# A change to a kernel

A Trainium2 kernel in raw Bass. Each change is traced through the code before it is run; then its result is given, and at the end why.

## The inputs

From the reference program:

~~~python
kernel_name = 'mk_adaln_attn_ffn_d1_seqx_r2_f6b2fd'
~~~

The reference program's inputs, by name, type and shape:

~~~text
x: float32 [8, 512, 512]
itok_B_0_30: int32 [8]
condB_zX: float32 [8]
condB_zY: float32 [8]
condB_zR: float32 [8]
L0_cond_weights: float32 [32, 512, 512]
L0_attn_time_maa_k: float32 [1, 1, 512]
L0_attn_time_maa_v: float32 [1, 1, 512]
L0_attn_time_maa_r: float32 [1, 1, 512]
L0_attn_time_maa_g: float32 [1, 1, 512]
L0_attn_time_decay: float32 [16, 1]
L0_attn_time_faaaa: float32 [16, 1]
L0_attn_Wr: float32 [512, 512]
L0_attn_Wk: float32 [512, 512]
L0_attn_Wv: float32 [512, 512]
L0_attn_Wg: float32 [512, 512]
L0_attn_Wo: float32 [512, 512]
L0_attn_ln_w: float32 [512]
L0_attn_ln_b: float32 [512]
L0_ffn_Wr: float32 [512, 8]
L0_ffn_br: float32 [8]
L0_ffn_W1: float32 [8, 512, 512]
L0_ffn_b1: float32 [8, 512]
L0_ffn_W2: float32 [8, 512, 512]
L0_ffn_b2: float32 [8, 512]
~~~

## The kernel

This version passes the check below. Parts that the changes do not touch are left out, as marked.

~~~python
from contextlib import ExitStack
import numpy as np
import concourse.bass as bass
from concourse import mybir
F32 = mybir.dt.float32
F32R = mybir.dt.float32r
I32 = mybir.dt.int32
ACT = mybir.ActivationFunctionType
ALU = mybir.AluOpType
AX = mybir.AxisListType
P = 128
B, T, D = 8, 512, 512
KT = D // P
H, N = 16, 32
G = P // N
E = 8
CAP = B * T // E
EW = D + 4
META_GATE, META_TOKEN = D, D + 1
TRASH_ROWS = 2 * CAP
# ... lines 21 to 27 stand in the diff
C_EOFF = C_PRI + E
C_TOK = C_EOFF + E
C_TRASH = C_TOK + KT
CW = C_TRASH + 2 * KT
def shape_constants():
# ... lines 33 to 36 left out
    parts = [p == q, p < q, p // N == q // N, np.maximum(q - p - 1, 0), q > p, q + 0 * p,
             P - 1 - p, one * (E - np.arange(E)), one * (CAP * np.arange(E)), B * T + KT * p + r,
             B * T + KT * p + r + 1, B * T + CAP + KT * p + r + 1]
# ... lines 40 to 42 left out
class Step:
    def __init__(self, reg, off):
        self.reg, self.off = reg, off
    def __sub__(self, k):
        return Step(self.reg, self.off - k)
    def __add__(self, k):
        return Step(self.reg, self.off + k)
    def at(self, per, k):
        return self.reg * per + (self.off * per + k)
    def exists(self):
        return not isinstance(self.reg, int) or 0 <= self.reg + self.off < B
    def index(self):
        return self.reg + self.off
def wait(eng, sem, value):
    if isinstance(value, int) and value <= 0:
        return
    eng.wait_ge(sem, value)
def build(nc, x, subj, zxyr, wcond, maa, wproj, wo, decay_heads, decay_rows, bonus, ln_wb, router_w,
# ... lines 61 to 63 left out
    with ctx:
        def sb(name, shape, dt=F32):
            return ctx.enter_context(nc.sbuf_tensor(name, shape, dt))
        def sb_a(name, shape, dt=F32):
            return attention_memory.enter_context(nc.sbuf_tensor(name, shape, dt))
        def sb_e(name, shape, dt=F32):
            return experts_memory.enter_context(nc.sbuf_tensor(name, shape, dt))
        def sem(name):
            return ctx.enter_context(nc.semaphore(name))
# ... lines 73 to 78 left out
        maa_sb = sb("maa_sb", [P, 4, KT])
# ... lines 80 to 84 left out
        zs = sb("zs", [P, 3, B])
        zq = sb("zq", [P, 2, B])
        rw_sb = sb("rw_sb", [P, KT, E])
        rb_sb = sb("rb_sb", [P, E])
        subj_sb = sb("subj_sb", [1, B], I32)
# ... lines 90 to 93 left out
        trash = sb("trash", [P, KT])
        slot_i = sb("slot_i", [P, KT], I32)
        b1_sb = sb("b1_sb", [P, E, KT])
# ... lines 97 to 126 stand in the diff
        rows_sb = sb_e("rows_sb", [P, 2, KT * EW])
        w_hi = sb_e("w_hi", [P, 2, 2, KT, D], F32R)
        w_lo = sb_e("w_lo", [P, 2, 2, KT, D], F32R)
        xt_hi = sb_e("xt_hi", [P, KT, CAP], F32R)
        xt_lo = sb_e("xt_lo", [P, KT, CAP], F32R)
        ht = sb_e("ht", [P, KT, CAP])
        ht_hi = sb_e("ht_hi", [P, KT, CAP], F32R)
        ht_lo = sb_e("ht_lo", [P, KT, CAP], F32R)
        res = sb_e("res", [P, 2, KT, D])
        b2_sb = sb_e("b2_sb", [P, 2, D])
        experts_memory.close()
        bank = [ctx.enter_context(nc.psum_tensor(f"bank{i}", [P, 512], F32)) for i in range(8)]
        LOW, HIGH = bank[:4], bank[4:]
# ... lines 140 to 145 left out
        s_xw = sem("s_xw")
        s_wp = [sem(f"s_wp{i}") for i in range(5)]
# ... lines 148 to 154 left out
        s_cond = sem("s_cond")
# ... lines 156 to 159 left out
        s_log = sem("s_log")
        s_pre = sem("s_pre")
        s_sc = sem("s_sc")
        s_ktr = sem("s_ktr")
        s_kv = sem("s_kv")
# ... lines 165 to 170 stand in the diff
        s_sq = sem("s_sq")
        s_sd = sem("s_sd")
        s_aff = sem("s_aff")
# ... lines 174 to 180 stand in the diff
        s_nrm = sem("s_nrm")
        s_wv = sem("s_wv")
        s_x1 = sem("s_x1")
# ... lines 184 to 188 left out
        s_rbd = sem("s_rbd")
# ... lines 190 to 208 left out
        block = ctx.enter_context(nc.Block())
        N_ZERO = 16 * (E + 2)
        N_TAB = 2 + 2 * H + 3
        n_cst, n_cst2 = 6 * 16, 5 * 16
        def used_wait(eng, b, p, tt):
            if tt < KT - 1:
# ... lines 215 to 220 stand in the diff
            with eng.Fori(0, B - 3) as i:
                body(Step(i, 2))
            for b in range(B - 1, B + 2):
                body(Step(0, b))
        def load_weights(sp, t, e):
            n = t.index() * 2 + e
            sp.dma_start(w_raw[:, e, 0, :, :],
                         w1[bass.ds(n, 1)].rearrange("a (k p) f -> p (a k) f", p=P)).then_inc(s_we[e], 16)
            sp.dma_start(w_raw[:, e, 1, :, :],
                         w2[bass.ds(n, 1)].rearrange("a (k p) f -> p (a k) f", p=P)).then_inc(s_we[e], 16)
        def load_rows(sp, t, e):
            n = t.index() * 2 + e
            sp.dma_start(rows_sb[:, e, :],
                         slots[bass.ds(n * CAP, CAP)].rearrange("(p r) c -> p (r c)", r=KT)).then_inc(s_ein[e], 16)
            sp.dma_start(b2_sb[:, e, :], b2[bass.ds(n, 1)].to_broadcast([P, D])).then_inc(s_ein[e], 16)
        @block.sync
        def _(sp):
# ... lines 238 to 241 left out
            sp.dma_start(bonus_sb[:], bonus.to_broadcast([P, H])).then_inc(s_cst, 16)
            sp.dma_start(maa_sb[:], maa).then_inc(s_cst, 16)
            sp.dma_start(zs[:], zxyr.to_broadcast([P, 3, B])).then_inc(s_cst, 16)
# ... lines 245 to 254 stand in the diff
            sp.dma_start(rb_sb[:], router_b.to_broadcast([P, E])).then_inc(s_cst2, 16)
            sp.dma_start(b1_sb[:], b1).then_inc(s_cst2, 16)
# ... lines 257 to 265 stand in the diff
                    wait(sp, s_lv, (b - 2).at(4, 4))
                    wait(sp, s_lq, (b - 2).at(4, 4))
                    wait(sp, s_store, (b - 2).at(16, 16))
                    sp.dma_start(x1h[:, 1:KT + 1, :],
                                 x[bass.ds((b - 1).index(), 1)].rearrange("a (p r) t -> (a p) r t", r=KT)
                                 ).then_inc(s_resid, 16)
                    sp.wait_ge(s_x1, (b - 1).at(4, 4))
                    sp.dma_start(out[bass.ds((b - 1).index() * T, T)].rearrange("(p r) t -> p r t", r=KT),
                                 x1h[:, 1:KT + 1, :]).then_inc(s_store, 16)
                    for lo, hi in ((1, 113), (113, P)):
                        sp.dma_start(x1h[lo:hi, 0, :], x1h[lo - 1:hi - 1, KT, :]).then_inc(s_halo, 16)
                    for lo, hi in ((0, 112), (112, P - 1)):
# ... lines 278 to 291 stand in the diff
                        load_weights(sp, Step(0, 0), e)
                body(Step(0, b))
            sp.wait_ge(s_scat, 64 * B + N_ZERO)
            for e in range(2):
                load_rows(sp, Step(0, 0), e)
            with sp.Fori(0, E // 2 - 1) as i:
                for e in range(2):
                    sp.wait_ge(s_wlo, Step(i, 0).at(4, 2 * e + 2))
                    load_weights(sp, Step(i, 1), e)
                for e in range(2):
                    sp.wait_ge(s_etr, Step(i, 0).at(8, 4 * e + 4))
                    sp.wait_ge(s_tok, Step(i, 0).at(8, 4 * e + 4))
                    sp.wait_ge(s_b2, Step(i, 0).at(8, 4 * e + 4))
                    load_rows(sp, Step(i, 1), e)
# ... lines 306 to 334 stand in the diff
                        ins.then_inc(s_used, 1)
            def output_product(b):
                pe.wait_ge(s_wp[4], 16)
                pe.wait_ge(s_z, b.at(4, 4))
                for r in range(KT):
                    nxt = b + 1
                    if nxt.exists():
                        pe.wait_ge(s_pev, nxt.at(16, 4 * PR_ + r + 1))
                    else:
# ... lines 344 to 350 stand in the diff
                for k in range(KT):
                    if (b + 2).exists():
                        wait(pe, s_pev, (b + 2).at(16, 4 * PG_ + k + 1))
# ... lines 354 to 359 left out
                    for r in range(KT):
                        last = pe.transpose(HIGH[k][:, r * P:(r + 1) * P], du[:, r, k * P:(k + 1) * P], ident)
                    last.then_inc(s_dtr, 1)
# ... lines 363 to 367 left out
                for k in range(KT):
                    pe.wait_ge(s_dev, b.at(4, k + 1))
                    for r in range(KT):
                        last = pe.matmul(LOW[0][:, r * E:(r + 1) * E], dut[:, k % 2, r * P:(r + 1) * P],
# ... lines 372 to 374 left out
            def prefix(b):
# ... lines 376 to 378 left out
                pe.matmul(LOW[1][:, 0:E], tri, cnt[:], start=True, stop=False, skip_group_check=True)
                pe.matmul(LOW[1][:, E:2 * E], ones[:], cnt[:], start=False, stop=True,
                          skip_group_check=True).then_inc(s_pre, 1)
            def scores(b, c):
                for g in range(KT):
# ... lines 384 to 386 left out
                        pe.wait_ge(s_dev, (b - 2).at(4, g + 1))
                    else:
                        pe.wait_ge(s_pev, b.at(16, 4 * PG_ + g + 1))
# ... lines 390 to 396 stand in the diff
                    wait(pe, s_st, b.at(5, (1, 2)[c - 1]))
                elif (b - 1).exists():
                    pe.wait_ge(s_x1, (b - 1).at(4, 3))
                else:
                    pe.wait_ge(s_pev, b.at(16, 4 * PR_ + 3))
            def k_transpose(b, c):
                bank_of_state(b, c)
                for g in range(KT):
                    last = pe.transpose(LOW[2][:, g * P:(g + 1) * P], kr[:, 0, g, c * P:(c + 1) * P], ident)
                last.then_inc(s_ktr, 1)
            def state_product(b, c):
                pe.wait_ge(s_kdec, b.at(3, c + 1))
                for g in range(KT):
                    last = pe.matmul(LOW[2][:, g * P:(g + 1) * P], kdec[:, g * P:(g + 1) * P],
# ... lines 411 to 421 left out
            def from_state(b, c):
# ... lines 423 to 425 left out
                for g in range(KT):
                    last = pe.matmul(LOW[c % 2][:, g * P:(g + 1) * P], state[:, c % 2, g, :], rdec[:, c % 2, g, :],
                                     start=g == 0, stop=False, skip_group_check=True)
                last.then_inc(s_inter, 1)
            def from_scores(b, c):
                if c == 0:
                    bank_of_y(b, 0)
                for g in range(KT):
                    pe.wait_ge(s_mask, b.at(16, 4 * c + g + 1))
                    for i in range(G):
                        h0 = g * P + i * N
                        last = pe.matmul(LOW[c % 2][i * N:(i + 1) * N, g * P:(g + 1) * P], v_sb[:, c, h0:h0 + N],
# ... lines 438 to 443 left out
            def cond_bank(b, m):
                if m > 0:
                    pe.wait_ge(s_hev, (b + 1).at(4, m))
                elif (b - 1).exists():
                    pe.wait_ge(s_x1, (b - 1).at(4, 4))
                else:
                    pe.wait_ge(s_pev, b.at(16, 4 * PR_ + 4))
            def body(b):
# ... lines 452 to 471 left out
                if b.exists():
                    project(b, PK_, LOW, free_k)
                    project(b, PR_, LOW, free_r)
                if (b - 1).exists():
                    output_product(b - 1)
                if b.exists():
                    project(b, PG_, HIGH, free_g)
                if (b - 2).exists():
                    logits(b - 2)
                if not b.exists():
                    if (b - 2).exists():
# ... lines 483 to 488 stand in the diff
                    if c > 0:
# ... lines 490 to 496 stand in the diff
                        variance(b, c - 1)
                    if c < KT - 1:
# ... lines 499 to 502 left out
            for m in range(KT):
                if m == 0:
                    pe.wait_ge(s_cst, n_cst)
# ... lines 506 to 515 stand in the diff
                for k in range(KT):
                    if not first:
                        pe.wait_ge(s_relu, t.at(16, 8 * (e - 1) + 2 * k + 2))
                    for r in range(KT):
                        last = pe.transpose(LOW[k][:, r * P:(r + 1) * P], rows[:, r, k * P:(k + 1) * P], ident)
                    last.then_inc(s_etr, 1)
            def e_up(t, e):
                pe.wait_ge(s_wlo, t.at(4, 2 * e + 1))
                pe.wait_ge(s_xlo, t.at(8, 4 * e + 4))
                for k in range(KT):
                    for m in range(KT):
                        ins = split_product(LOW[m][:], w_hi[:, e, 0, k, m * P:(m + 1) * P],
# ... lines 528 to 531 left out
            def e_down(t, e, part, first):
                if part == 0:
                    pe.wait_ge(s_wlo, t.at(4, 2 * e + 2))
                for m in (2 * part, 2 * part + 1):
                    pe.wait_ge(s_hlo, t.at(8, 4 * e + m + 1))
                    for r in range(KT):
                        if m == 0 and not first:
                            pe.wait_ge(s_b2, t.at(8, 4 * (e - 1) + r + 1))
                        ins = split_product(HIGH[r][:], ht_hi[:, m, r * P:(r + 1) * P],
# ... lines 541 to 562 left out
        def _(act):
# ... lines 564 to 567 left out
            for h in range(H):
                act.activation(decay[:, h // G, h % G, :], cst[:, C_LAG:C_LAG + P], ACT.Exp,
                               scale=rate_h[:, 1, h:h + 1]).then_inc(s_exp, 1)
            act.activation(kpow[:], rate_h[:, 1, :], ACT.Exp, scale=cst[:, C_TAIL:C_TAIL + 1]).then_inc(s_exp, 1)
            for g in range(KT):
                act.activation(rpow[:, g, :], cst[:, C_Q:C_Q + P], ACT.Exp,
                               scale=rate_p[:, 1, g:g + 1]).then_inc(s_exp, 1)
            act.activation(wpow[:], rate_p[:, 1, :], ACT.Exp, scale=float(P)).then_inc(s_exp, 1)
            def h_evac(b, m, src):
                if m == 0:
                    wait(act, s_mix, (b - 1).at(16, 16))
                act.wait_ge(s_cond, b.at(4, m + 1))
                act.activation(hs[:, m, 1:T + 1], src[:], ACT.Copy).then_inc(s_hev, 1)
            def w_high(t, e, w):
# ... lines 582 to 590 stand in the diff
                    if m == 0:
                        if p == PV_:
# ... lines 593 to 598 stand in the diff
                        act.activation(zt[:, m, :].rearrange("p (r q) -> p r q", r=KT),
                                       banks[m][:].rearrange("p (q r) -> p r q", r=KT), ACT.Gelu).then_inc(s_pev, 1)
                    else:
                        o = v_sb[:, m, :] if p == PV_ else kr[:, p - PK_, m, :]
                        act.activation(o, banks[m][:], ACT.Copy).then_inc(s_pev, 1)
# ... lines 604 to 609 stand in the diff
                act.wait_ge(s_tab, N_TAB)
                act.activation(lq[:, r % 2, :], x1h[:, r + 1, :], ACT.Identity, bias=zq[:, 1, bass.ds(b.index(), 1)],
                               scale=zq[:, 0, bass.ds(b.index(), 1)]).then_inc(s_lq, 1)
            def du_evac(b):
                for k in range(KT):
                    act.wait_ge(s_dtr, b.at(4, k + 1))
                    if k >= 2:
# ... lines 617 to 654 stand in the diff
                    act.wait_ge(s_z, b.at(4, c - 1))
                else:
                    wait(act, s_z, b.at(4, c - 2 + 1))
                act.activation(yc[:, c % 2, :], LOW[c % 2][:], ACT.Copy).then_inc(s_sq, 1)
                wait(act, s_nrm, b.at(8, 2 * c))
                act.activation(sq[:], LOW[c % 2][:], ACT.Square).then_inc(s_sq, 1)
# ... lines 661 to 666 stand in the diff
                    act.activation(y, y, ACT.Identity, bias=lnwb[:, 1, g:g + 1], scale=lnwb[:, 0, g:g + 1]).then_inc(s_aff, 1)
            attention_bodies(act, body)
            def e_evac(t, e):
                for k in range(KT):
                    act.wait_ge(s_etr, t.at(8, 4 * e + k + 1))
                    act.activation(xt_hi[:, k, :], LOW[k][:], ACT.Copy).then_inc(s_xhi, 1)
            def e_relu(t, e, first):
                for m in range(KT):
# ... lines 675 to 680 left out
                    act.activation(ht[:, m, :], LOW[m][:], ACT.Relu, bias=b1_col).then_inc(s_relu, 1)
# ... lines 682 to 701 left out
        def _(dve):
# ... lines 703 to 709 left out
            dve.tensor_scalar(blk_mean[:], blk, 1.0 / N, None, ALU.mult).then_inc(s_init, 1)
            dve.wait_ge(s_exp, 2)
            dve.tensor_scalar(rate_h[:, 1, :], rate_h[:, 0, :], HUGE_RATE, -1.0, ALU.min, ALU.mult).then_inc(s_tab, 1)
            dve.tensor_scalar(rate_p[:, 1, :], rate_p[:, 0, :], HUGE_RATE, -1.0, ALU.min, ALU.mult).then_inc(s_tab, 1)
            for h in range(H):
                d = decay[:, h // G, h % G, :]
                dve.wait_ge(s_exp, 2 + h + 1)
                dve.tensor_tensor(d, d, cst[:, C_GT:C_GT + P], ALU.mult).then_inc(s_tab, 1)
            for h in range(H):
                d = decay[:, h // G, h % G, :]
                dve.wait_ge(s_tab, 2 + h + 1)
                dve.scalar_tensor_tensor(d, ident, bonus_sb[:, h:h + 1], d, ALU.mult, ALU.add).then_inc(s_tab, 1)
            n_tab = N_TAB - 3
            dve.tensor_scalar(zq[:, 0, :], zs[:, 2, :], -1.0, None, ALU.mult).then_inc(s_tab, 1)
# ... lines 724 to 744 stand in the diff
                dve.tensor_tensor(lqr, lqr, y, ALU.mult).then_inc(s_lap, 1)
                dve.wait_ge(s_lap, b.at(20, 5 * r + 3))
                dve.scalar_tensor_tensor(lqr, lhr, zs[:, 0, bass.ds(s, 1)], lqr, ALU.mult, ALU.add).then_inc(s_lap, 1)
                dve.wait_ge(s_lap, b.at(20, 5 * r + 4))
                dve.wait_ge(s_lv, b.at(4, r + 1))
                dve.scalar_tensor_tensor(du[:, r, 0:D], lvr, zs[:, 1, bass.ds(s, 1)], lqr, ALU.mult,
                                         ALU.add).then_inc(s_lap, 1)
            def residual(b):
                dve.wait_ge(s_resid, b.at(16, 16))
                for r in range(KT):
                    dve.wait_ge(s_o, b.at(4, r + 1))
                    dve.tensor_tensor(x1h[:, r + 1, :], LOW[r][:], x1h[:, r + 1, :], ALU.add).then_inc(s_x1, 1)
# ... lines 757 to 760 left out
            def router(b, part):
# ... lines 762 to 769 left out
                mx, cm, se, gate, pn, en, keep, slot = (rs[:, i, :] for i in range(8))
# ... lines 771 to 815 left out
                a = step(dve.tensor_tensor(slot, slot, keep, ALU.mult))
                after(a)
                dve.wait_ge(s_scat, b.at(64, N_ZERO))
                a = step(dve.tensor_tensor(slot_i[:], slot, trash[:], ALU.add))
                assert a == 24
                step(dve.tensor_scalar(du[:, :, META_TOKEN], trash[:], 1.0 - B * T, None, ALU.add))
                after(25)
                step(dve.tensor_scalar(trash[:], trash[:], float(T), None, ALU.add))
                step(dve.tensor_copy(du[:, :, META_GATE], gate))
                for r in range(KT):
                    step(dve.tensor_scalar(du[:, r, 0:D], du[:, r, 0:D], gate[:, r:r + 1], None, ALU.mult))
# ... lines 827 to 839 stand in the diff
                    dve.wait_ge(s_pv, b.at(16, 4 * (c - 1) + i + 1))
                else:
                    wait(dve, s_pv, b.at(16, i - 3))
                dve.tensor_tensor(att[:, i, :], HIGH[i][:], decay[:, i, :, :].rearrange("p h q -> p (h q)"),
                                  ALU.mult).then_inc(s_mask, 1)
            def k_decay(b, c):
                dve.wait_ge(s_ktr, b.at(3, c + 1))
                wait(dve, s_kv, b.at(3, c))
                dve.tensor_tensor(kdec[:].rearrange("p (h n) -> p h n", n=N), LOW[2][:].rearrange("p (h n) -> p h n", n=N),
                                  kpow[:].unsqueeze(2).to_broadcast([P, H, N]), ALU.mult).then_inc(s_kdec, 1)
            def state_step(b, c):
                dve.wait_ge(s_kv, b.at(3, c + 1))
                new = st_new[:] if c else state[:, 1, :, :].rearrange("p g q -> p (g q)")
                if c == 0:
                    wait(dve, s_inter, b.at(3, 0))
                    wait(dve, s_wst, b.at(2, 0))
                dve.tensor_tensor(new.rearrange("p (g q) -> p g q", g=KT), LOW[2][:].rearrange("p (g q) -> p g q", g=KT),
                                  blk.unsqueeze(1).to_broadcast([P, KT, P]), ALU.mult).then_inc(s_st, 1)
                if c:
                    dve.wait_ge(s_st, b.at(5, 2 * c))
                    dve.wait_ge(s_wst, b.at(2, c))
                    dst = state[:, (c + 1) % 2, :, :].rearrange("p g q -> p (g q)")
                    dve.tensor_tensor(dst, st_new[:], st_old[:], ALU.add).then_inc(s_st, 1)
            def w_low(t, e, w):
                dve.wait_ge(s_whi, t.at(4, 2 * e + w + 1))
                dve.tensor_tensor(w_lo[:, e, w, :, :], w_raw[:, e, w, :, :], w_hi[:, e, w, :, :].bitcast(F32),
                                  ALU.subtract).then_inc(s_wlo, 1)
            def divide(b, c):
                dve.wait_ge(s_sd, b.at(4, c + 1))
                dve.reciprocal(sq[:], sq[:]).then_inc(s_nrm, 1)
# ... lines 870 to 925 stand in the diff
                dve.wait_ge(s_ein[e], t.at(32, 32))
                wait(dve, s_add[e], t.at(64, 0))
                dve.tensor_scalar(tok_f[:, e, :], rows[:, :, META_TOKEN], 0.0, None, ALU.is_equal).then_inc(s_tok, 1)
                dve.wait_ge(s_tok, t.at(8, 4 * e + 1))
                dve.tensor_tensor(tok_f[:, e, :], tok_f[:, e, :],
                                  cst[:, C_TRASH + e * KT:C_TRASH + (e + 1) * KT], ALU.mult).then_inc(s_tok, 1)
                dve.tensor_copy(gate_e[:, e, :], rows[:, :, META_GATE]).then_inc(s_tok, 1)
                dve.wait_ge(s_tok, t.at(8, 4 * e + 3))
                dve.scalar_tensor_tensor(tok_i[:, e, :], tok_f[:, e, :], -1.0, rows[:, :, META_TOKEN], ALU.add,
                                         ALU.add).then_inc(s_tok, 1)
# ... lines 936 to 968 left out
            with dve.Fori(0, E // 2 - 2) as i:
                pair(Step(i, 1), False)
            pair(Step(0, E // 2 - 1), True)
        @block.gpsimd
        def _(pool):
# ... lines 974 to 976 left out
            for e in range(2):
                at = B * T + e * CAP
                pool.dma_start(out[at:at + CAP].rearrange("(p r) c -> p r c", r=KT), du[:, :, 0:D]).then_inc(s_scat, 16)
            pool.wait_ge(s_cst2, n_cst2)
# ... lines 981 to 991 stand in the diff
                    wait(pool, s_inter, b.at(3, 0))
                pool.tensor_tensor(rdec[:, c % 2, :, :], kr[:, 1, :, c * P:(c + 1) * P], rpow[:], ALU.mult).then_inc(s_rdec, 1)
            def state_decay(b, c):
                pool.wait_ge(s_st, b.at(5, 2 * c - 1))
                pool.tensor_tensor(st_old[:].rearrange("p (g q) -> p g q", g=KT), state[:, c % 2, :, :],
                                   wpow[:].unsqueeze(2).to_broadcast([P, KT, P]), ALU.mult).then_inc(s_wst, 1)
            def z_product(b, c):
                pool.wait_ge(s_aff, b.at(16, 4 * c + 4))
                pool.wait_ge(s_pev, b.at(16, 16))
                q = P // KT
                z = zt[:].rearrange("p g (r q) -> p g r q", r=KT)[:, :, :, c * q:(c + 1) * q]
                pool.tensor_tensor(z, yc[:, c % 2, :].rearrange("p (g q r) -> p g r q", g=KT, r=KT), z,
                                   ALU.mult).then_inc(s_z, 1)
            def scatter(b):
                pool.wait_ge(s_rt, b.at(NR, NR))
                pool.sem_inc(s_pool_on, 1)
                pool.wait_ge(s_scat, N_ZERO)
                for r in range(KT):
# ... lines 1010 to 1018 stand in the diff
                if (b - 2).exists():
                    scatter(b - 2)
                if b.exists():
                    state_decay(b, 1)
# ... lines 1023 to 1029 stand in the diff
                pool.wait_ge(s_tok, t.at(8, 4 * e + 4))
                for r in range(KT):
                    pool.wait_ge(s_gate, t.at(8, 4 * e + r + 1))
                    pool.sem_inc(s_pool_on, 1)
                    pool.wait_ge(s_store, 16 * B)
                    pool.indirect_dma_start(out, bass.IndirectOffsetOnAxis(tok_i[:, e, r:r + 1], 0),
                                            res[:, e, r, :], None, compute_op=ALU.add).then_inc(s_add[e], 16)
            with pool.Fori(0, E // 2) as i:
                for e in range(2):
                    add_rows(Step(i, 0), e)
# ... lines 1040 to 1079 left out
~~~

## The check

Each version is built for the chip and then run in the instruction-level simulator with its race detector on. The run must end, and the outputs must be finite and agree with the reference within bounds. A version can fail by a data race, a semaphore race, a deadlock, NaN or inf, wrong values, a read of memory that it has not written, or a refusal by the build. The simulator fills memory that was never written with NaN and refuses most reads of bytes that still belong to an earlier tile.

## Change 1, to the kernel above

~~~diff
--- before.py
+++ after.py
@@ -21,7 +21,7 @@
 GN_EPS = 1e-5 * 64
 HUGE_RATE = 1e30
 PV_, PK_, PR_, PG_ = range(4)
-RING = 8
+RING = 4
 C_ID, C_TRI, C_BLK, C_LAG, C_GT, C_Q = (128 * i for i in range(6))
 C_TAIL = 6 * 128
 C_PRI = C_TAIL + 1
@@ -97,30 +97,35 @@
         tok_f = sb("tok_f", [P, 2, KT])
         tok_i = sb("tok_i", [P, 2, KT], I32)
         gate_e = sb("gate_e", [P, 2, KT])
-        wts = sb_a("wts", [P, 5, KT, D])
-        xw = sb_a("xw", [P, 2, KT * EW])
+        p_hi = sb_a("p_hi", [P, 4, KT, D], F32R)
+        p_lo = sb_a("p_lo", [P, 4, KT, D], F32R)
+        wo_sb = sb_a("wo_sb", [P, KT, D])
+        with ExitStack() as overlaid:
+            xw = overlaid.enter_context(nc.sbuf_tensor("xw", [P, 2, KT, T], F32))
+        mix_hi = sb_a("mix_hi", [P, RING, T], F32R)
+        mix_lo = sb_a("mix_lo", [P, RING, T], F32R)
         hs = sb_a("hs", [P, KT, T + 1])
-        mix = sb_a("mix", [P, RING, T])
         kr = sb_a("kr", [P, 2, KT, T])
         v_sb = sb_a("v_sb", [P, KT, D])
+        att = sb_a("att", [P, KT, G * P])
         decay = sb_a("decay", [P, KT, G, P])
-        att = sb_a("att", [P, KT, G * P])
-        rbd = sb_a("rbd", [P, 2, KT, G, P])
+        rbd = sb_a("rbd", [P, KT, G, P])
         rdec = sb_a("rdec", [P, 2, KT, P])
         kdec = sb_a("kdec", [P, D])
         state = sb_a("state", [P, 2, KT, P])
         st_new = kdec
         st_old = sb_a("st_old", [P, D])
+        mixed = (kdec, st_old)
         zt = sb_a("zt", [P, KT, T])
         yc = sb_a("yc", [P, 2, D])
         sq = sb_a("sq", [P, D])
         x1h = sb_a("x1h", [P, KT + 2, D])
         du = sb_a("du", [P, KT, EW])
-        lh = sb_a("lh", [P, 2, D])
-        lv = sb_a("lv", [P, 2, D])
-        lq = sb_a("lq", [P, 2, D])
+        rpow = sb_a("rpow", [P, KT, P])
+        lv, lq = att[:, 0:2, :], att[:, 2:4, :]
+        lh = rdec[:].rearrange("p c g q -> p c (g q)")
         dut = lh
-        rpow = sb_a("rpow", [P, KT, P])
+        p_raw = (att[:], zt[:], x1h[:, 0:KT, :], kr[:, 1, :, :])
         attention_memory.close()
         w_raw = sb_e("w_raw", [P, 2, 2, KT, D])
         sb_e("o_weights", [P, KT, D])
@@ -165,6 +170,8 @@
         s_inter = sem("s_inter")
         s_pv = sem("s_pv")
         s_var = sem("s_var")
+        s_phi = sem("s_phi")
+        s_mhi = sem("s_mhi")
         s_pev = sem("s_pev")
         s_hev = sem("s_hev")
         s_dev = sem("s_dev")
@@ -174,7 +181,9 @@
         s_lq = sem("s_lq")
         s_rex = sem("s_rex")
         s_diff = sem("s_diff")
+        s_mixed = sem("s_mixed")
         s_mix = sem("s_mix")
+        s_plo = sem("s_plo")
         s_mask = sem("s_mask")
         s_kdec = sem("s_kdec")
         s_st = sem("s_st")
@@ -215,6 +224,9 @@
                 wait(eng, s_used, b.at(12, 3 * p + tt + 1))
             else:
                 wait(eng, s_proj, b.at(16, 4 * p + 4))
+        def after_attention(eng, b):
+            if b.exists():
+                eng.wait_ge(s_pv, b.at(16, 16))
         def attention_bodies(eng, body):
             for b in range(2):
                 body(Step(0, b))
@@ -245,10 +257,13 @@
             sp.wait_ge(s_subj, 16)
             def load_xw(b):
                 s = sp.value_load(subj_sb[0:1, bass.ds(b.index(), 1)], min_val=0, max_val=wcond.shape[0] - 1)
-                sp.dma_start(xw[:, 0, 0:KT * T],
-                             x[bass.ds(b.index(), 1)].rearrange("a (p r) t -> (a p) (r t)", r=KT)).then_inc(s_xw, 16)
-                sp.dma_start(xw[:, 1, 0:KT * T],
-                             wcond[bass.ds(s, 1)].rearrange("a (p r) t -> (a p) (r t)", r=KT)).then_inc(s_xw, 16)
+                xs = x[bass.ds(b.index(), 1)].rearrange("a (p r) t -> (a p) r t", r=KT)
+                ws = wcond[bass.ds(s, 1)].rearrange("a (p r) t -> (a p) r t", r=KT)
+                for r in range(KT):
+                    if (b - 1).exists():
+                        used_wait(sp, b - 1, PG_, r)
+                    sp.dma_start(xw[:, 0, r, :], xs[:, r, :]).then_inc(s_xw, 16)
+                    sp.dma_start(xw[:, 1, r, :], ws[:, r, :]).then_inc(s_xw, 16)
             load_xw(Step(0, 0))
             sp.dma_start(lnwb[:], ln_wb).then_inc(s_cst2, 16)
             sp.dma_start(rw_sb[:], router_w.rearrange("(k p) e -> p k e", p=P)).then_inc(s_cst2, 16)
@@ -257,9 +272,9 @@
             sp.dma_start(trash[:], consts[:, C_TOK:C_TOK + KT]).then_inc(s_cst2, 16)
             for p in range(5):
                 src = wproj[p] if p < 4 else wo
-                sp.dma_start(wts[:, p, :, :], src.rearrange("(k p) o -> p k o", p=P)).then_inc(s_wp[p], 16)
-            sp.wait_ge(s_cond, 4)
-            load_xw(Step(0, 1))
+                dst = p_raw[p] if p < 4 else wo_sb[:]
+                sp.dma_start(dst, src.rearrange("(k p) o -> p k o", p=P)).then_inc(s_wp[p], 16)
+            sp.wait_ge(s_plo, PR_ + 1)
             def body(b):
                 if (b - 1).exists():
                     wait(sp, s_lap, (b - 2).at(20, 20))
@@ -278,14 +293,13 @@
                         sp.dma_start(x1h[lo:hi, KT + 1, :], x1h[lo + 1:hi + 1, 1, :]).then_inc(s_halo, 16)
                     sp.dma_start(x1h[0:1, 0, :], x1h[0:1, 2, :]).then_inc(s_halo, 16)
                     sp.dma_start(x1h[P - 1:P, KT + 1, :], x1h[P - 1:P, KT - 1, :]).then_inc(s_halo, 16)
-                if (b + 2).exists():
-                    sp.wait_ge(s_cond, (b + 1).at(4, 4))
-                    load_xw(b + 2)
+                if b.exists() and (b + 1).exists():
+                    load_xw(b + 1)
             for b in range(2):
                 body(Step(0, b))
-            with sp.Fori(0, B - 4) as i:
+            with sp.Fori(0, B - 3) as i:
                 body(Step(i, 2))
-            for b in range(B - 2, B + 2):
+            for b in range(B - 1, B + 2):
                 if b == B:
                     sp.wait_ge(s_proj, 16 * B)
                     for e in range(2):
@@ -306,29 +320,30 @@
             sp.wait_ge(s_store, 16 * B)
         @block.tensor
         def _(pe):
+            def split_product(dst, lhs_hi, lhs_lo, rhs_hi, rhs_lo, start, stop):
+                pe.matmul(dst, lhs_hi, rhs_hi, start=start, stop=False)
+                pe.matmul(dst, lhs_hi, rhs_lo, start=False, stop=False)
+                return pe.matmul(dst, lhs_lo, rhs_hi, start=False, stop=stop)
             def cond_tile(b, m, dst):
-                xv = xw[:, 0, 0:KT * T].rearrange("p (r t) -> p r t", r=KT)
-                wv = xw[:, 1, 0:KT * T].rearrange("p (r t) -> p r t", r=KT)
                 if m == 0:
-                    pe.wait_ge(s_xw, b.at(32, 32))
+                    pe.wait_ge(s_xw, b.at(128, 128))
                 for r in range(KT):
-                    last = pe.matmul(dst[:], xv[:, r, m * P:(m + 1) * P], wv[:, r, :], start=r == 0, stop=r == KT - 1)
+                    last = pe.matmul(dst[:], xw[:, 0, r, m * P:(m + 1) * P], xw[:, 1, r, :], start=r == 0, stop=r == KT - 1)
                 last.then_inc(s_cond, 1)
             def project(b, p, banks, free):
-                wait(pe, s_wp[p], 16)
-                if p == PV_:
-                    pe.wait_ge(s_wv, 3)
+                pe.wait_ge(s_plo, p + 1)
                 for tt in range(KT):
                     pe.wait_ge(s_mix, b.at(16, 4 * p + tt + 1))
-                    mx = mix[:, (4 * p + tt) % RING, :]
+                    j = (4 * p + tt) % RING
                     for m in range(KT):
                         if tt == 0:
                             free(m)
+                        ms = slice(m * P, (m + 1) * P)
                         if p == PV_:
-                            lhs, rhs = mx[:, m * P:(m + 1) * P], wts[:, p, tt, :]
+                            operands = (mix_hi[:, j, ms], mix_lo[:, j, ms], p_hi[:, p, tt, :], p_lo[:, p, tt, :])
                         else:
-                            lhs, rhs = wts[:, p, tt, m * P:(m + 1) * P], mx
-                        ins = pe.matmul(banks[m][:], lhs, rhs, start=tt == 0, stop=tt == KT - 1)
+                            operands = (p_hi[:, p, tt, ms], p_lo[:, p, tt, ms], mix_hi[:, j, :], mix_lo[:, j, :])
+                        ins = split_product(banks[m][:], *operands, tt == 0, tt == KT - 1)
                         if tt == KT - 1:
                             ins.then_inc(s_proj, 1)
                     if tt < KT - 1:
@@ -344,7 +359,7 @@
                         wait(pe, s_sd, b.at(4, 4))
                         wait(pe, s_st, b.at(5, 5))
                     for k in range(KT):
-                        last = pe.matmul(LOW[r][:], zt[:, k, r * P:(r + 1) * P], wts[:, 4, k, :],
+                        last = pe.matmul(LOW[r][:], zt[:, k, r * P:(r + 1) * P], wo_sb[:, k, :],
                                          start=k == 0, stop=k == KT - 1)
                     last.then_inc(s_o, 1)
             def logits(b):
@@ -390,7 +405,7 @@
                     if g == 0:
                         pe.wait_ge(s_rbd, b.at(16, 4 * c + 4))
                     pe.matmul(HIGH[g][:], kr[:, 0, g, c * P:(c + 1) * P],
-                              rbd[:, c % 2, g, :, :].rearrange("p i q -> p (i q)"), start=True,
+                              rbd[:, g, :, :].rearrange("p i q -> p (i q)"), start=True,
                               stop=True).then_inc(s_sc, 1)
             def bank_of_state(b, c):
                 if c > 0:
@@ -483,6 +498,9 @@
                         prefix(b - 2)
                     return
                 for c in range(KT):
+                    if c == KT - 1 and (b + 1).exists():
+                        cond_bank(b, c)
+                        cond_tile(b + 1, c, LOW[3])
                     scores(b, c)
                     if c < KT - 1:
                         k_transpose(b, c)
@@ -490,7 +508,7 @@
                         from_scores(b, c - 1)
                     elif (b - 2).exists():
                         prefix(b - 2)
-                    if (b + 1).exists():
+                    if c < KT - 1 and (b + 1).exists():
                         cond_bank(b, c)
                         cond_tile(b + 1, c, LOW[3])
                     if c > 0:
@@ -506,10 +524,6 @@
                     pe.wait_ge(s_init, 2)
                 cond_tile(Step(0, 0), m, LOW[m])
             attention_bodies(pe, body)
-            def split_product(dst, lhs_hi, lhs_lo, rhs_hi, rhs_lo, start, stop):
-                pe.matmul(dst, lhs_hi, rhs_hi, start=start, stop=False)
-                pe.matmul(dst, lhs_hi, rhs_lo, start=False, stop=False)
-                return pe.matmul(dst, lhs_lo, rhs_hi, start=False, stop=stop)
             def e_transpose(t, e, first):
                 pe.wait_ge(s_ein[e], t.at(32, 32))
                 rows = rows_sb[:, e, :].rearrange("p (r c) -> p r c", r=KT)
@@ -582,9 +596,27 @@
                 if w == 0:
                     act.wait_ge(s_we[e], t.at(32, 32))
                 act.activation(w_hi[:, e, w, :, :], w_raw[:, e, w, :, :], ACT.Copy).then_inc(s_whi, 1)
+            def mix_high(b, t):
+                j = t - RING
+                if t == 0:
+                    act.wait_ge(s_cond, b.at(4, 4))
+                used_wait(act, b if j >= 0 else b - 1, (j % 16) // 4, j % 4)
+                act.wait_ge(s_mixed, b.at(16, t + 1))
+                act.activation(mix_hi[:, t % RING, :], mixed[t % 2][:], ACT.Copy).then_inc(s_mhi, 1)
+            def p_high(p):
+                if p == PV_:
+                    act.wait_ge(s_wv, 3)
+                else:
+                    act.wait_ge(s_wp[p], 16)
+                act.activation(p_hi[:, p, :, :], p_raw[p], ACT.Copy).then_inc(s_phi, 1)
+            p_high(PV_)
             act.wait_ge(s_init, 2)
             for m in range(KT):
                 h_evac(Step(0, 0), m, LOW[m])
+            for t in range(KT):
+                mix_high(Step(0, 0), t)
+            for p in (PK_, PR_, PG_):
+                p_high(p)
             def proj_evac(b, p, banks):
                 for m in range(KT):
                     act.wait_ge(s_proj, b.at(16, 4 * p + m + 1))
@@ -593,6 +625,7 @@
                             wait(act, s_pv, b.at(16, 0))
                         if p == PR_:
                             wait(act, s_rbd, b.at(16, 0))
+                            act.wait_ge(s_plo, PG_ + 1)
                         if p == PG_:
                             wait(act, s_o, b.at(4, 0))
                     if p == PG_:
@@ -604,6 +637,7 @@
             def lap_factor(b, r):
                 if r == 0:
                     act.wait_ge(s_x1, b.at(4, 4))
+                    after_attention(act, b + 1)
                 if r >= 2:
                     act.wait_ge(s_lap, b.at(20, 5 * (r - 2) + 5))
                 act.sem_inc(s_act_on, 1)
@@ -617,38 +651,64 @@
                         act.wait_ge(s_log, b.at(4, k - 1))
                     act.activation(dut[:, k % 2, :], HIGH[k][:], ACT.Copy).then_inc(s_dev, 1)
             def body(b):
-                if b.exists():
+                now, before, last = b.exists(), (b - 1).exists(), (b - 2).exists()
+                if last:
+                    lap_factor(b - 2, 0)
+                    lap_factor(b - 2, 1)
+                if now:
+                    mix_high(b, 4)
+                    mix_high(b, 5)
                     proj_evac(b, PV_, HIGH)
-                if (b - 1).exists():
+                if before:
                     deviation(b - 1, KT - 1)
-                if not b.exists() and (b - 1).exists():
+                if not now and before:
                     act.wait_ge(s_pv, 16 * B)
                     for e in range(2):
                         for w in range(2):
                             w_high(Step(0, 0), e, w)
-                if (b - 2).exists():
-                    lap_factor(b - 2, 0)
-                    lap_factor(b - 2, 1)
-                if b.exists():
+                if now:
+                    mix_high(b, 6)
+                if before:
+                    affine(b - 1, KT - 1)
+                if now:
+                    mix_high(b, 7)
+                if last:
+                    lap_factor(b - 2, 2)
+                if now:
+                    mix_high(b, 8)
                     proj_evac(b, PK_, LOW)
-                if (b - 2).exists():
-                    lap_factor(b - 2, 2)
+                    mix_high(b, 9)
+                if last:
                     lap_factor(b - 2, 3)
-                if b.exists():
+                if now:
+                    mix_high(b, 10)
+                    mix_high(b, 11)
                     proj_evac(b, PR_, LOW)
+                    for t in range(12, 16):
+                        mix_high(b, t)
                     proj_evac(b, PG_, HIGH)
                 if (b - 2).exists():
                     du_evac(b - 2)
                     act.wait_ge(s_rt, (b - 2).at(NR, 3))
                     act.activation(lg[:, 2, :, :], lg[:, 1, :, :], ACT.Exp).then_inc(s_rex, 1)
                 if b.exists():
-                    for c in range(KT + 1):
+                    for c in range(KT):
+                        if c == KT - 1 and (b + 1).exists():
+                            h_evac(b + 1, c, LOW[3])
+                            mix_high(b + 1, 0)
                         if c > 0:
                             squares(b, c - 1)
-                        if c < KT and (b + 1).exists():
+                        if c < KT - 1 and (b + 1).exists():
                             h_evac(b + 1, c, LOW[3])
-                        if 0 < c < KT:
+                        if c == KT - 1 and (b + 1).exists():
+                            mix_high(b + 1, 1)
+                        if c > 0:
                             deviation(b, c - 1)
+                            affine(b, c - 1)
+                    if (b + 1).exists():
+                        mix_high(b + 1, 2)
+                        mix_high(b + 1, 3)
+                    squares(b, KT - 1)
             def squares(b, c):
                 act.wait_ge(s_pv, b.at(16, 4 * c + 4))
                 if c >= 2:
@@ -661,6 +721,7 @@
             def deviation(b, c):
                 act.wait_ge(s_var, b.at(4, c + 1))
                 act.activation(sq[:], LOW[c % 2][:], ACT.Sqrt, bias=eps[:]).then_inc(s_sd, 1)
+            def affine(b, c):
                 act.wait_ge(s_nrm, b.at(8, 2 * c + 2))
                 for g in range(KT):
                     y = yc[:, c % 2, g * P:(g + 1) * P]
@@ -724,21 +785,29 @@
             dve.tensor_tensor(zq[:, 1, :], zs[:, 0, :], zs[:, 1, :], ALU.add).then_inc(s_tab, 1)
             dve.wait_ge(s_tab, n_tab + 2)
             dve.scalar_tensor_tensor(zq[:, 1, :], zq[:, 1, :], -2.0, zs[:, 2, :], ALU.mult, ALU.add).then_inc(s_tab, 1)
-            def mixing(b, p):
-                for tt in range(KT):
-                    j = 4 * p + tt - RING
-                    m = mix[:, (4 * p + tt) % RING, :]
-                    if p == PV_:
-                        dve.wait_ge(s_hev, b.at(4, tt + 1))
-                    used_wait(dve, b if j >= 0 else b - 1, (j % 16) // 4, j % 4)
-                    dve.tensor_tensor(m, hs[:, tt, 0:T], hs[:, tt, 1:T + 1], ALU.subtract).then_inc(s_diff, 1)
-                    dve.wait_ge(s_diff, b.at(16, 4 * p + tt + 1))
-                    dve.scalar_tensor_tensor(m, m, maa_sb[:, p, tt:tt + 1], hs[:, tt, 1:T + 1],
-                                             ALU.mult, ALU.add).then_inc(s_mix, 1)
+            def mixed_tile(b, t):
+                p, tt = t // 4, t % 4
+                m = mixed[t % 2][:]
+                if p == PV_:
+                    dve.wait_ge(s_hev, b.at(4, tt + 1))
+                dve.tensor_tensor(m, hs[:, tt, 0:T], hs[:, tt, 1:T + 1], ALU.subtract).then_inc(s_diff, 1)
+                dve.wait_ge(s_diff, b.at(16, t + 1))
+                dve.scalar_tensor_tensor(m, m, maa_sb[:, p, tt:tt + 1], hs[:, tt, 1:T + 1],
+                                         ALU.mult, ALU.add).then_inc(s_mixed, 1)
+            def mixed_low(b, t):
+                dve.wait_ge(s_mhi, b.at(16, t + 1))
+                dve.tensor_tensor(mix_lo[:, t % RING, :], mixed[t % 2][:], mix_hi[:, t % RING, :].bitcast(F32),
+                                  ALU.subtract).then_inc(s_mix, 1)
+            def p_low(p):
+                dve.wait_ge(s_phi, p + 1)
+                dve.tensor_tensor(p_lo[:, p, :, :], p_raw[p], p_hi[:, p, :, :].bitcast(F32),
+                                  ALU.subtract).then_inc(s_plo, 1)
             def laplacian(b, r):
                 y = x1h[:, r + 1, :]
                 s = b.index()
                 lhr, lvr, lqr = lh[:, r % 2, :], lv[:, r % 2, :], lq[:, r % 2, :]
+                if r == 0:
+                    after_attention(dve, b + 1)
                 dve.tensor_tensor(lhr[:, 1:D - 1], y[:, 0:D - 2], y[:, 2:D], ALU.add).then_inc(s_lap, 1)
                 dve.tensor_scalar(lhr[:, 0:D:D - 1], y[:, 1:D - 1:D - 3], 2.0, None, ALU.mult).then_inc(s_lap, 1)
                 dve.wait_ge(s_lq, b.at(4, r + 1))
@@ -827,13 +896,10 @@
                 assert n[0] == NR
             def r_spread(b, c):
                 dve.wait_ge(s_pev, b.at(16, 12))
-                if c >= 2:
-                    dve.wait_ge(s_sc, b.at(16, 4 * (c - 2) + 4))
-                else:
-                    wait(dve, s_sc, b.at(16, 4 * (c - 2) + 4))
+                wait(dve, s_sc, b.at(16, 4 * c))
                 for i in range(G):
                     hp = slice(i * N, (i + 1) * N)
-                    dve.tensor_copy(rbd[hp, c % 2, :, i, :], kr[hp, 1, :, c * P:(c + 1) * P]).then_inc(s_rbd, 1)
+                    dve.tensor_copy(rbd[hp, :, i, :], kr[hp, 1, :, c * P:(c + 1) * P]).then_inc(s_rbd, 1)
             def mask(b, c, i):
                 dve.wait_ge(s_sc, b.at(16, 4 * c + i + 1))
                 if c > 0:
@@ -870,56 +936,70 @@
                 dve.wait_ge(s_nrm, b.at(8, 2 * c + 1))
                 dve.tensor_tensor(yc[:, c % 2, :], yc[:, c % 2, :], sq[:], ALU.mult).then_inc(s_nrm, 1)
             def body(b):
-                if (b - 2).exists():
+                now, before, last = b.exists(), (b - 1).exists(), (b - 2).exists()
+                if last:
                     dve.wait_ge(s_halo, (b - 2).at(96, 96))
                     dve.wait_ge(s_scat, (b - 2).at(64, N_ZERO))
-                for p in (PK_, PR_, PG_):
-                    if b.exists():
-                        mixing(b, p)
-                    if p == PK_ and (b - 1).exists():
+                for t in range(4, 16):
+                    if now:
+                        mixed_tile(b, t)
+                    if last and t in (4, 5, 9, 11):
+                        laplacian(b - 2, (4, 5, 9, 11).index(t))
+                    if t == 7 and before:
                         divide(b - 1, KT - 1)
-                    if (b - 2).exists():
-                        laplacian(b - 2, p - 1)
-                if (b - 2).exists():
-                    laplacian(b - 2, 3)
-                if b.exists():
+                    if now:
+                        mixed_low(b, t)
+                if now:
                     r_spread(b, 0)
-                    r_spread(b, 1)
-                if (b - 1).exists():
+                if before:
                     residual(b - 1)
-                if (b - 2).exists():
+                if last:
                     router(b - 2, 0)
-                if not b.exists() and (b - 1).exists():
+                if not now and before:
                     for e in range(2):
                         for w in range(2):
                             w_low(Step(0, 0), e, w)
-                if not b.exists():
+                if not now:
                     router(b - 2, 1)
                     return
                 for c in range(KT):
+                    v_mix = c == KT - 1 and (b + 1).exists()
+                    if v_mix:
+                        mixed_tile(b + 1, 0)
                     for i in range(G):
                         mask(b, c, i)
                         if i == 0 and c < KT - 1:
                             k_decay(b, c)
-                    if c < 2:
-                        r_spread(b, c + 2)
+                        if i == 1 and v_mix:
+                            mixed_low(b + 1, 0)
                     if c < KT - 1:
+                        r_spread(b, c + 1)
                         state_step(b, c)
+                    if v_mix:
+                        mixed_tile(b + 1, 1)
                     if c > 0:
                         divide(b, c - 1)
-                    if c == 0 and (b - 2).exists():
+                    if c == 0 and last:
                         router(b - 2, 1)
-                if (b + 1).exists():
-                    mixing(b + 1, PV_)
+                    if v_mix:
+                        mixed_low(b + 1, 1)
+                        for t in (2, 3):
+                            mixed_tile(b + 1, t)
+                            mixed_low(b + 1, t)
             dve.wait_ge(s_cst2, n_cst2)
-            wv = wts[:, PV_, :, :].rearrange("p k (h n) -> p k h n", n=N)
+            wv = p_raw[PV_].rearrange("p k (h n) -> p k h n", n=N)
             dve.wait_ge(s_wp[PV_], 16)
             dve.tensor_reduce(vmean[:], wv, AX.X, ALU.add).then_inc(s_wv, 1)
             dve.wait_ge(s_wv, 1)
             dve.tensor_scalar(vmean[:], vmean[:], 1.0 / N, None, ALU.mult).then_inc(s_wv, 1)
             dve.wait_ge(s_wv, 2)
             dve.tensor_tensor(wv, wv, vmean[:].unsqueeze(3).to_broadcast([P, KT, H, N]), ALU.subtract).then_inc(s_wv, 1)
-            mixing(Step(0, 0), PV_)
+            p_low(PV_)
+            for t in range(KT):
+                mixed_tile(Step(0, 0), t)
+                mixed_low(Step(0, 0), t)
+            for p in (PK_, PR_, PG_):
+                p_low(p)
             attention_bodies(dve, body)
             def tokens(t, e):
                 rows = rows_sb[:, e, :].rearrange("p (r c) -> p r c", r=KT)
@@ -981,11 +1061,15 @@
             pool.wait_ge(s_exp, 2 + H + 1 + KT + 1)
             def vertical(b, r):
                 pool.wait_ge(s_halo, b.at(96, 96))
+                if r == 0:
+                    after_attention(pool, b + 1)
                 if r >= 2:
                     pool.wait_ge(s_lap, b.at(20, 5 * (r - 2) + 5))
                 pool.tensor_tensor(lv[:, r % 2, :], x1h[:, r, :], x1h[:, r + 2, :], ALU.add).then_inc(s_lv, 1)
             def r_decay(b, c):
                 pool.wait_ge(s_pev, b.at(16, 12))
+                if c == 1 and (b - 2).exists():
+                    pool.wait_ge(s_log, (b - 2).at(4, 4))
                 if c >= 3:
                     pool.wait_ge(s_inter, b.at(3, c - 2))
                 else:
@@ -1010,9 +1094,11 @@
                     pool.indirect_dma_start(slots, bass.IndirectOffsetOnAxis(slot_i[:, r:r + 1], 0),
                                             du[:, r, :], None).then_inc(s_scat, 16)
             def body(b):
-                if (b - 2).exists():
-                    for r in range(KT):
+                for r in range(KT):
+                    if (b - 2).exists():
                         vertical(b - 2, r)
+                    if r == 1 and (b - 1).exists():
+                        z_product(b - 1, KT - 1)
                 if b.exists():
                     r_decay(b, 1)
                     r_decay(b, 2)
@@ -1023,7 +1109,7 @@
                     z_product(b, 0)
                     r_decay(b, 3)
                     state_decay(b, 2)
-                    for c in range(1, KT):
+                    for c in range(1, KT - 1):
                         z_product(b, c)
             attention_bodies(pool, body)
             def add_rows(t, e):
~~~

### Trace

1. The hunks, in diff order.
 - `RING` goes 8 to 4.
 - SBUF: `wts` becomes `p_hi`, `p_lo`, `wo_sb`. `xw` is closed at once, so `mix_hi`/`mix_lo` take its bytes. `rbd` is single; `mixed` is (`kdec`, `st_old`); `lv`/`lq` lie in `att`, `lh`/`dut` in `rdec`, `p_raw` in `att`, `zt`, `x1h`, `kr`.
 - New semaphores `s_phi`, `s_mhi`, `s_mixed`, `s_plo`; new helper `after_attention`.
 - SP: `load_xw` in eight DMAs, one batch ahead; weights go to `p_raw`; loop bounds change.
 - PE: three-matmul projections, `wo_sb` in `output_product`, single `rbd`, `cond_tile` moved for c=3.
 - ACT: `mix_high`, `p_high`, `affine` split from `deviation`, body reordered.
 - DVE: `mixed_tile`, `mixed_low`, `p_low`, `r_spread` one chunk ahead, body reordered.
 - Pool: new waits in `vertical` and `r_decay`; `z_product(b, 3)` moves to the next body.

2. Space. `p_hi`+`p_lo`+`wo_sb` is 73728 B against 40960 for `wts`. `xw` costs nothing beyond the mix pair (16384, as old `mix`), saving 16512; `rbd` saves 8192; `lh`, `lv`, `lq` save 12288. Net is -4224 B, so the attention part shrinks.

3. Does `xw` collide with the mix ring? `xw[:, 0, r]` is `mix_hi` slot r, `xw[:, 1, r]` is `mix_lo` slot r (2048 B each). `load_xw(b+1)` waits `used_wait(sp, b, PG_, r)`: for b=0, r=0 that is `s_used` ≥ 10, for r=3 `s_proj` ≥ 16. In the other direction `mix_high(b, 0)` waits `s_cond` ≥ 4b+4, and `mixed_low` follows `s_mhi`. Both directions are ordered. The count is eight DMAs × 16 = 128, matching `b.at(128, 128)`.

4. The ring of 4: t=4 waits for use of (p 0, tt 0), `s_used` ≥ 12b+1; t=15 waits for j=11, (2,3), `s_proj` ≥ 16b+12; t=0 of batch 0 gives a negative value and is skipped. This agrees with PE's increments.

5. `p_raw`: `x1h` is first loaded after `s_plo` ≥ 3, and `kr[:, 1]` is first written after `s_plo` ≥ 4, which also precedes the PG evacuation into `zt`. `att` is masked only after `s_sc`, which descends from PE's `s_plo` waits. `p_low(PV_)` reads after `s_phi`, which follows `s_wv` ≥ 3. Each first use is covered.

6. Can ACT and DVE block each other in a middle body, b=3? DVE: tile4, laplacian 0, low4, tile5, laplacian 1, low5, tile6, low6, tile7, divide(2,3), low7. ACT: factors 0 and 1, high4, high5, PV evacuation, deviation(2,3), high6, affine, high7. divide needs `s_sd` from deviation, already issued; affine needs divide, which needs only high6. Later, laplacian 2 needs Pool's `vertical` 2, behind `z_product(2, 3)`, behind that affine. At c=3, high1 needs tile1, which stands before divide(b,2). No cycle appears in the printed lines.

7. `mixed` aliases: `state_decay(b, 1)` waits `s_st` of `state_step(b, 0)`, later on DVE than low15; tiles 0 and 1 of b+1 come after `state_step(b, 2)`. `rdec` as `dut` is closed by `pool.wait_ge(s_log, (b - 2).at(4, 4))` before `r_decay(b, 1)`.

8. The experts' overlay. `attention_memory.close()` frees all, then `w_raw`, `o_weights`, `rows_sb`, `w_hi`, `w_lo` are laid from the same base. In bytes: `w_raw` 0–32768, `o_weights` 32768–40960, `rows_sb` to 57472, `w_hi` 57472–90240, `w_lo` 90240–123008. Formerly `wts[:, 4]` sat at 32768–40960, exactly under the never-written `o_weights`. Now `p_hi` is 0–32768, `p_lo` 32768–65536, and `wo_sb` 65536–73728. So `o_weights` shields part of `p_lo`, while `wo_sb` lies under `w_hi[:, 0, 0]` (57472–65664, last 128 B) and `w_hi[:, 0, 1]` (65664–73856).

9. When is `wo_sb` last read? `output_product(b - 1)` at b=8, for batch 7, waits `s_z` ≥ 32. That needs Pool's `z_product(7, 3)`, which needs `s_aff` ≥ 16·7+16, from `affine(7, 3)`. ACT body 8 runs `deviation(b - 1, KT - 1)`, then `act.wait_ge(s_pv, 16 * B)` and four `w_high(Step(0, 0), e, w)`, and only afterwards `affine(b - 1, KT - 1)`.

10. Could something hold `w_high` back? It waits only `s_we[e]` ≥ 32, and SP issues those loads for b == B after `s_proj` ≥ 128, before its own body. Nothing on ACT's path to `w_high` waits for `s_o` of batch 7. So `w_hi` is written first, and the chain affine, `s_aff`, `z_product`, `s_z`, `output_product(7)` orders PE's read after it. The order is certain, so this is not a race: PE multiplies batch 7 by rounded expert weights in place of `wo`.

11. A second overlap: `hs` ends at 98320, `kr` at 114720, `v_sb` at 122912, and `att` starts there; `w_lo` runs to 123008. `vertical(7, 0)` writes `lv[:, 0, :]`, the start of `att`, over the last 96 B of `w_lo[:, 1, 1]`. Pool first passes `scatter(6)`, whose `s_rt` follows `w_low` on DVE, so this too is an ordered overwrite.

12. Weighing. Step 10 holds on every schedule: the bytes are written, finite, and belong to live expert weights, so neither NaN nor a hang follows. Batch 7's attention residual, its routing and its output rows come from the wrong matrix. A refusal of the stale name `wo_sb` is the lesser possibility, an overlap reported as a race another. The forecast is finite outputs that miss the reference.

Verdict before the run: it gives wrong values (chance of passing: 4 in 100).

### Result

The version read memory that it had not written, or went out of bounds.

~~~text
RuntimeError: Attempt to read data for sbuf tensor wo_sb (id: 35) accessed memory that's potentially conflicting with
  - w_hi (line 70, 
~~~

## Trying a fix

Steps 8 to 10 found the fault: the message's `wo_sb` lies under its `w_hi`. `wo_sb` needs the `o_weights` bytes. Step 11's slip needs `decay` before `att`; alike, `b2_sb` (180352–184448) lies over `x1h` (174112–186400), whose last store needs a wait. The message is cut.

~~~diff
--- before.py
+++ after.py
@@ -99,6 +99,6 @@
         gate_e = sb("gate_e", [P, 2, KT])
         p_hi = sb_a("p_hi", [P, 4, KT, D], F32R)
+        wo_sb = sb_a("wo_sb", [P, KT, D])
         p_lo = sb_a("p_lo", [P, 4, KT, D], F32R)
-        wo_sb = sb_a("wo_sb", [P, KT, D])
         with ExitStack() as overlaid:
             xw = overlaid.enter_context(nc.sbuf_tensor("xw", [P, 2, KT, T], F32))
@@ -108,6 +108,6 @@
         kr = sb_a("kr", [P, 2, KT, T])
         v_sb = sb_a("v_sb", [P, KT, D])
+        decay = sb_a("decay", [P, KT, G, P])
         att = sb_a("att", [P, KT, G * P])
-        decay = sb_a("decay", [P, KT, G, P])
         rbd = sb_a("rbd", [P, KT, G, P])
         rdec = sb_a("rdec", [P, 2, KT, P])
@@ -307,4 +307,5 @@
                 body(Step(0, b))
             sp.wait_ge(s_scat, 64 * B + N_ZERO)
+            sp.wait_ge(s_store, 16 * B)
             for e in range(2):
                 load_rows(sp, Step(0, 0), e)
~~~

`wo_sb` moves to 32768–40960, under the unwritten `o_weights`; `p_lo` then ends at 73728 and is dead once `s_proj` reaches 128. `w_lo` ends 96 B inside `decay`, last read by the masks that precede `s_pv` 128. The total is unchanged. The added wait counts eight stores, all issued earlier by SP, so it cannot block. The remaining risk is an ordering fault in left-out expert lines that the first refusal hid; passing is likelier. Chance of passing: 84 in 100.

The patched version passed the check.

The run confirms that the refused read is gone; the patched version was not run on a chip. Moving `wo_sb` cures that fault. No run tested the `decay` swap or the new wait alone. "whose last store needs a wait" is unproven: it guesses that no left-out line orders that store. The wait adds order that may be unneeded. No further place shows itself.

## Why change 1 failed

The deciding rule is the check's own: the simulator "refuses most reads of bytes that still belong to an earlier tile". The order of the write before the read comes from ACT's program order, with `w_high` before `affine(7, 3)`, and from the waits that lead from there to PE. Before the change, `wts[:, 4]` held `wo` exactly under the unwritten `o_weights`, so no expert write reached it. A chip would be harmed: that order makes PE read expert weights as `wo` for batch 7 (not run).

The trace in hindsight. Steps 8 to 10 reached the cause, and their byte counts and semaphore values hold on a recount. Step 12 went wrong: "A refusal of the stale name `wo_sb` is the lesser possibility". It assumed that the run would continue to a comparison of outputs. The check's sentence on stale bytes covers what step 10 had already shown. Finite wrong values would be the expectation on a chip, not in this check.

Step 11's second overlap is sound, but no run shows it, since the read of `wo_sb` was refused first. The patched version lacks it: `decay` takes 122912–131104 and is last read by the masks of batch 7, and `att` starts after it, beyond the end of `w_lo` at 123008.

To carry over. When a resized buffer moves inside overlaid memory, recompute the byte range of every spacer and of each buffer that is read or written after the overlay's first write. If the overlay's write falls on bytes of such a buffer and is ordered before a read of them that expects the old data, this simulator refuses most such reads, rather than letting wrong values reach the outputs.
